# Start-up of the DLRM tower kernel: first-chunk tile preparation, MLP weight loading and the lag of the row sums

A Trainium2 kernel in raw Bass, reviewed for correctness before it was run.

## The reference

~~~python
import numpy as np
import jax
import jax.numpy as jnp
def _softmax(x, axis=-1):
    return jax.nn.softmax(x, axis=axis)
def _gelu(x):
    return jax.nn.gelu(x, approximate=True)
def _silu(x):
    return jax.nn.silu(x)
def _sigmoid(x):
    return jax.nn.sigmoid(x)
def _layernorm(x, axis=-1, eps=1e-05):
    m = jnp.mean(x, axis=axis, keepdims=True)
    v = jnp.var(x, axis=axis, keepdims=True)
    return (x - m) / jnp.sqrt(v + eps)
def _scatter_add(tgt, idx, src, axis=0):
    return tgt.at[idx].add(src)
def _segment_sum(src, seg, n):
    return jax.ops.segment_sum(src, seg, n)
kernel_name = 'mk_dlrm_tower_d1_rec_r8_b513ad'
def setup_inputs(seed: int=0):
    np.random.seed(seed)
    _w = jnp.asarray
    def _rec_inputs():
        import jax
        import jax.numpy as jnp
        _tk = jax.random.key(seed)
        dense_ctx = jax.random.normal(jax.random.fold_in(_tk, 190), (2048, 16), jnp.float32)
        ids = jnp.stack([jax.random.randint(jax.random.fold_in(_tk, 200 + f), (2048,), 0, v, jnp.int32) for f, v in enumerate([125000, 125000, 125000, 1000, 1000, 1250, 1250, 12500, 1250, 12500, 1250, 1250, 1250, 1250, 1000, 1000, 12500, 12500, 12500, 1000, 1250, 1250, 12500, 1250, 1250, 1000, 12500, 1250, 1250, 1000, 1000, 1000, 1000, 1000, 1250, 1250, 1000, 1000, 1250, 1000])], axis=1)
        tbl_0 = 0.05 * jax.random.normal(jax.random.fold_in(_tk, 500 + 0), (125000, 64), jnp.float32)
        tbl_1 = 0.05 * jax.random.normal(jax.random.fold_in(_tk, 500 + 1), (125000, 64), jnp.float32)
        tbl_2 = 0.05 * jax.random.normal(jax.random.fold_in(_tk, 500 + 2), (125000, 64), jnp.float32)
        tbl_3 = 0.05 * jax.random.normal(jax.random.fold_in(_tk, 500 + 3), (1000, 64), jnp.float32)
        tbl_4 = 0.05 * jax.random.normal(jax.random.fold_in(_tk, 500 + 4), (1000, 64), jnp.float32)
        tbl_5 = 0.05 * jax.random.normal(jax.random.fold_in(_tk, 500 + 5), (1250, 64), jnp.float32)
        tbl_6 = 0.05 * jax.random.normal(jax.random.fold_in(_tk, 500 + 6), (1250, 64), jnp.float32)
        tbl_7 = 0.05 * jax.random.normal(jax.random.fold_in(_tk, 500 + 7), (12500, 64), jnp.float32)
        tbl_8 = 0.05 * jax.random.normal(jax.random.fold_in(_tk, 500 + 8), (1250, 64), jnp.float32)
        tbl_9 = 0.05 * jax.random.normal(jax.random.fold_in(_tk, 500 + 9), (12500, 64), jnp.float32)
        tbl_10 = 0.05 * jax.random.normal(jax.random.fold_in(_tk, 500 + 10), (1250, 64), jnp.float32)
        tbl_11 = 0.05 * jax.random.normal(jax.random.fold_in(_tk, 500 + 11), (1250, 64), jnp.float32)
        tbl_12 = 0.05 * jax.random.normal(jax.random.fold_in(_tk, 500 + 12), (1250, 64), jnp.float32)
        tbl_13 = 0.05 * jax.random.normal(jax.random.fold_in(_tk, 500 + 13), (1250, 64), jnp.float32)
        tbl_14 = 0.05 * jax.random.normal(jax.random.fold_in(_tk, 500 + 14), (1000, 64), jnp.float32)
        tbl_15 = 0.05 * jax.random.normal(jax.random.fold_in(_tk, 500 + 15), (1000, 64), jnp.float32)
        tbl_16 = 0.05 * jax.random.normal(jax.random.fold_in(_tk, 500 + 16), (12500, 64), jnp.float32)
        tbl_17 = 0.05 * jax.random.normal(jax.random.fold_in(_tk, 500 + 17), (12500, 64), jnp.float32)
        tbl_18 = 0.05 * jax.random.normal(jax.random.fold_in(_tk, 500 + 18), (12500, 64), jnp.float32)
        tbl_19 = 0.05 * jax.random.normal(jax.random.fold_in(_tk, 500 + 19), (1000, 64), jnp.float32)
        tbl_20 = 0.05 * jax.random.normal(jax.random.fold_in(_tk, 500 + 20), (1250, 64), jnp.float32)
        tbl_21 = 0.05 * jax.random.normal(jax.random.fold_in(_tk, 500 + 21), (1250, 64), jnp.float32)
        tbl_22 = 0.05 * jax.random.normal(jax.random.fold_in(_tk, 500 + 22), (12500, 64), jnp.float32)
        tbl_23 = 0.05 * jax.random.normal(jax.random.fold_in(_tk, 500 + 23), (1250, 64), jnp.float32)
        tbl_24 = 0.05 * jax.random.normal(jax.random.fold_in(_tk, 500 + 24), (1250, 64), jnp.float32)
        tbl_25 = 0.05 * jax.random.normal(jax.random.fold_in(_tk, 500 + 25), (1000, 64), jnp.float32)
        tbl_26 = 0.05 * jax.random.normal(jax.random.fold_in(_tk, 500 + 26), (12500, 64), jnp.float32)
        tbl_27 = 0.05 * jax.random.normal(jax.random.fold_in(_tk, 500 + 27), (1250, 64), jnp.float32)
        tbl_28 = 0.05 * jax.random.normal(jax.random.fold_in(_tk, 500 + 28), (1250, 64), jnp.float32)
        tbl_29 = 0.05 * jax.random.normal(jax.random.fold_in(_tk, 500 + 29), (1000, 64), jnp.float32)
        tbl_30 = 0.05 * jax.random.normal(jax.random.fold_in(_tk, 500 + 30), (1000, 64), jnp.float32)
        tbl_31 = 0.05 * jax.random.normal(jax.random.fold_in(_tk, 500 + 31), (1000, 64), jnp.float32)
        tbl_32 = 0.05 * jax.random.normal(jax.random.fold_in(_tk, 500 + 32), (1000, 64), jnp.float32)
        tbl_33 = 0.05 * jax.random.normal(jax.random.fold_in(_tk, 500 + 33), (1000, 64), jnp.float32)
        tbl_34 = 0.05 * jax.random.normal(jax.random.fold_in(_tk, 500 + 34), (1250, 64), jnp.float32)
        tbl_35 = 0.05 * jax.random.normal(jax.random.fold_in(_tk, 500 + 35), (1250, 64), jnp.float32)
        tbl_36 = 0.05 * jax.random.normal(jax.random.fold_in(_tk, 500 + 36), (1000, 64), jnp.float32)
        tbl_37 = 0.05 * jax.random.normal(jax.random.fold_in(_tk, 500 + 37), (1000, 64), jnp.float32)
        tbl_38 = 0.05 * jax.random.normal(jax.random.fold_in(_tk, 500 + 38), (1250, 64), jnp.float32)
        tbl_39 = 0.05 * jax.random.normal(jax.random.fold_in(_tk, 500 + 39), (1000, 64), jnp.float32)
        _rk = jax.random.fold_in(_tk, 7)
        W_top1 = 0.0354441 * jax.random.normal(jax.random.fold_in(_tk, 801), (796, 512), jnp.float32)
        W_top2 = 0.0441942 * jax.random.normal(jax.random.fold_in(_tk, 802), (512, 256), jnp.float32)
        W_top3 = 0.0625 * jax.random.normal(jax.random.fold_in(_tk, 803), (256, 1), jnp.float32)
        b_top1 = jnp.zeros((512,), jnp.float32)
        b_top2 = jnp.zeros((256,), jnp.float32)
        return (dense_ctx, ids, tbl_0, tbl_1, tbl_2, tbl_3, tbl_4, tbl_5, tbl_6, tbl_7, tbl_8, tbl_9, tbl_10, tbl_11, tbl_12, tbl_13, tbl_14, tbl_15, tbl_16, tbl_17, tbl_18, tbl_19, tbl_20, tbl_21, tbl_22, tbl_23, tbl_24, tbl_25, tbl_26, tbl_27, tbl_28, tbl_29, tbl_30, tbl_31, tbl_32, tbl_33, tbl_34, tbl_35, tbl_36, tbl_37, tbl_38, tbl_39, W_top1, b_top1, W_top2, b_top2, W_top3)
    dense_ctx, ids, tbl_0, tbl_1, tbl_2, tbl_3, tbl_4, tbl_5, tbl_6, tbl_7, tbl_8, tbl_9, tbl_10, tbl_11, tbl_12, tbl_13, tbl_14, tbl_15, tbl_16, tbl_17, tbl_18, tbl_19, tbl_20, tbl_21, tbl_22, tbl_23, tbl_24, tbl_25, tbl_26, tbl_27, tbl_28, tbl_29, tbl_30, tbl_31, tbl_32, tbl_33, tbl_34, tbl_35, tbl_36, tbl_37, tbl_38, tbl_39, W_top1, b_top1, W_top2, b_top2, W_top3 = _rec_inputs()
    def _L0_rec_setup():
        import jax, jax.numpy as jnp
        import numpy as np
        B, N, E = (1024, 40, 64)
        P = N * (N - 1) // 2
        def _pair_indices(n):
            row, col = ([], [])
            for i in range(n - 1):
                for j in range(i + 1, n):
                    row.append(i)
                    col.append(j)
            return (np.asarray(row), np.asarray(col))
        key = jax.random.key(seed)
        k1, k2 = jax.random.split(key)
        inputs = jax.random.normal(k1, (B, N, E), dtype=jnp.float32)
        std = float(np.sqrt(2.0 / (E + E)))
        param = jax.random.normal(k2, (E, P, E), dtype=jnp.float32) * std
        return {'inputs': inputs, 'param': param}
    _L0_rec_all = _L0_rec_setup()
    _L0_rec_in = {k: v for k, v in _L0_rec_all.items() if k in ('param',)}
    del _L0_rec_all
    return {'dense_ctx': dense_ctx, 'ids': ids, 'tbl_0': tbl_0, 'tbl_1': tbl_1, 'tbl_2': tbl_2, 'tbl_3': tbl_3, 'tbl_4': tbl_4, 'tbl_5': tbl_5, 'tbl_6': tbl_6, 'tbl_7': tbl_7, 'tbl_8': tbl_8, 'tbl_9': tbl_9, 'tbl_10': tbl_10, 'tbl_11': tbl_11, 'tbl_12': tbl_12, 'tbl_13': tbl_13, 'tbl_14': tbl_14, 'tbl_15': tbl_15, 'tbl_16': tbl_16, 'tbl_17': tbl_17, 'tbl_18': tbl_18, 'tbl_19': tbl_19, 'tbl_20': tbl_20, 'tbl_21': tbl_21, 'tbl_22': tbl_22, 'tbl_23': tbl_23, 'tbl_24': tbl_24, 'tbl_25': tbl_25, 'tbl_26': tbl_26, 'tbl_27': tbl_27, 'tbl_28': tbl_28, 'tbl_29': tbl_29, 'tbl_30': tbl_30, 'tbl_31': tbl_31, 'tbl_32': tbl_32, 'tbl_33': tbl_33, 'tbl_34': tbl_34, 'tbl_35': tbl_35, 'tbl_36': tbl_36, 'tbl_37': tbl_37, 'tbl_38': tbl_38, 'tbl_39': tbl_39, 'W_top1': W_top1, 'b_top1': b_top1, 'W_top2': W_top2, 'b_top2': b_top2, 'W_top3': W_top3, 'L0_rec_param': _L0_rec_in['param']}
def reference(dense_ctx, ids, tbl_0, tbl_1, tbl_2, tbl_3, tbl_4, tbl_5, tbl_6, tbl_7, tbl_8, tbl_9, tbl_10, tbl_11, tbl_12, tbl_13, tbl_14, tbl_15, tbl_16, tbl_17, tbl_18, tbl_19, tbl_20, tbl_21, tbl_22, tbl_23, tbl_24, tbl_25, tbl_26, tbl_27, tbl_28, tbl_29, tbl_30, tbl_31, tbl_32, tbl_33, tbl_34, tbl_35, tbl_36, tbl_37, tbl_38, tbl_39, W_top1, b_top1, W_top2, b_top2, W_top3, L0_rec_param):
    import jax
    import jax.numpy as jnp
    def _L0_rec_ref(inputs, param):
        import jax, jax.numpy as jnp
        import numpy as np
        B, N, E = (1024, 40, 64)
        P = N * (N - 1) // 2
        def _pair_indices(n):
            row, col = ([], [])
            for i in range(n - 1):
                for j in range(i + 1, n):
                    row.append(i)
                    col.append(j)
            return (np.asarray(row), np.asarray(col))
        n = inputs.shape[1]
        rowidx, colidx = _pair_indices(n)
        p = inputs[:, rowidx]
        q = inputs[:, colidx]
        out = jnp.einsum('bie,fie,bif->bi', p, param, q)
        return out[:, None, :]
    e = jnp.stack([tbl_0[ids[:, 0]], tbl_1[ids[:, 1]], tbl_2[ids[:, 2]], tbl_3[ids[:, 3]], tbl_4[ids[:, 4]], tbl_5[ids[:, 5]], tbl_6[ids[:, 6]], tbl_7[ids[:, 7]], tbl_8[ids[:, 8]], tbl_9[ids[:, 9]], tbl_10[ids[:, 10]], tbl_11[ids[:, 11]], tbl_12[ids[:, 12]], tbl_13[ids[:, 13]], tbl_14[ids[:, 14]], tbl_15[ids[:, 15]], tbl_16[ids[:, 16]], tbl_17[ids[:, 17]], tbl_18[ids[:, 18]], tbl_19[ids[:, 19]], tbl_20[ids[:, 20]], tbl_21[ids[:, 21]], tbl_22[ids[:, 22]], tbl_23[ids[:, 23]], tbl_24[ids[:, 24]], tbl_25[ids[:, 25]], tbl_26[ids[:, 26]], tbl_27[ids[:, 27]], tbl_28[ids[:, 28]], tbl_29[ids[:, 29]], tbl_30[ids[:, 30]], tbl_31[ids[:, 31]], tbl_32[ids[:, 32]], tbl_33[ids[:, 33]], tbl_34[ids[:, 34]], tbl_35[ids[:, 35]], tbl_36[ids[:, 36]], tbl_37[ids[:, 37]], tbl_38[ids[:, 38]], tbl_39[ids[:, 39]]], axis=1)
    z = _L0_rec_ref(e, L0_rec_param)
    z = z.reshape(z.shape[0], -1)
    h = jnp.concatenate([z, dense_ctx], axis=1)
    h = jnp.maximum(h @ W_top1 + b_top1, 0.0)
    h = jnp.maximum(h @ W_top2 + b_top2, 0.0)
    y = h @ W_top3
    return y
_drawn_inputs = setup_inputs
def setup_inputs(seed=0):
    import zlib
    import numpy as np
    out = dict(_drawn_inputs(seed))
    spreads = {'b_top1': (0.0, 0.1), 'b_top2': (0.0, 0.1)}
    factors = {}
    for name, (base, spread) in spreads.items():
        noise = np.random.default_rng([zlib.crc32(name.encode()), seed]).standard_normal(out[name].shape)
        drawn = base * np.exp(spread * noise) if base else spread * noise
        out[name] = jnp.asarray(drawn.astype(out[name].dtype))
    for name, factor in factors.items():
        out[name] = (out[name] * factor).astype(out[name].dtype)
    return out
~~~

## The kernel before

This version passed the check below.

~~~python
from contextlib import ExitStack
import concourse.bass as bass
from concourse import mybir
F32 = mybir.dt.float32
F32R = mybir.dt.float32r
I32 = mybir.dt.int32
ALU = mybir.AluOpType
ACT = mybir.ActivationFunctionType
P = 128
E = 64
FIELDS = 40
BATCH = 2048
DENSE = 16
H1, H2 = 512, 256
TILES = FIELDS // 2
NB = 512
CHUNKS = BATCH // NB
BT = NB // P
UNITS = [(m, k) for m in range(TILES) for k in range(m + 1)]
NU = len(UNITS)
BLOCKS = [(u, jj, k == m) for u, (m, k) in enumerate(UNITS) for jj in ((0, 1) if k < m else (1,))]
NBLK = len(BLOCKS)
BLOCKS_OF = [[b for b, (v, _, _) in enumerate(BLOCKS) if v == u] for u in range(NU)]
IDX = FIELDS * BT
PIECE = 10
NPIECE = NBLK // PIECE
PW = PIECE * P
RAW_SLOTS, W_SLOTS = 2, 4
G_SLOTS = 10
Q_SLOTS = 5
T_SLOTS = 3
PROD_SLOTS = 10
LAG = 4
ZB = 64
ZT = -(-NBLK // ZB)
DENSE_ROW = 16
GROUPS = 4
SUMS = 2 * GROUPS
START = 1
HEAD_TILES = 4
HEAD_PIECES = 3
HEAD_GATHERS = 10
POOL_FROM = 9
LAST = NU - TILES
LAST_BLOCK = BLOCKS_OF[LAST][0]
HEAD_AT = [LAST + 6 + 3 * t for t in range(HEAD_TILES)]
SUB_DELAY = 2
def pair(i, j):
    return i * FIELDS - i * (i + 1) // 2 + j - i - 1
def z_row(b):
    t, v = divmod(b, ZB)
    return t, 32 * (v % GROUPS) + 2 * (v // GROUPS)
def first_unit(m):
    return m * (m + 1) // 2
def units_through_piece(n):
    return BLOCKS[PIECE * (n + 1) - 1][0] + 1 if n >= 0 else 0
def sums_before(u):
    return -(-(BLOCKS_OF[u][-1] + 1) // SUMS) * SUMS if u >= 0 else 0
def prep_step(m):
    return max(s for s in range(m) if m * m - s * s >= 9)
def prep_plan():
    transposes, splits = {}, {}
    for m in range(HEAD_TILES, TILES):
        s = prep_step(m)
        transposes.setdefault(first_unit(s), []).append(m)
        splits.setdefault(min(first_unit(s) + SUB_DELAY, first_unit(m)), []).append(m)
    return transposes, splits
def pool_plan():
    gather_time, lead, tower_time = 20, 10, 48
    needed = {m: prep_step(m) ** 2 for m in range(HEAD_TILES, TILES)}
    needed.update({TILES + t: LAST_BLOCK + 2 * (u - LAST) for t, u in enumerate(HEAD_AT)})
    needed.update({TILES + m: NBLK + tower_time + needed[m] for m in range(HEAD_TILES, HEAD_GATHERS)})
    tasks, start = [], float("inf")
    for m in reversed(range(HEAD_GATHERS, TILES + HEAD_GATHERS)):
        start = min(needed[m], start) - gather_time
        tasks.append((start - lead, "gather", m))
    for n in range(HEAD_PIECES, NPIECE):
        tasks.append((PIECE * (n - HEAD_PIECES) + 3, "split", n))
    return [(kind, n) for _, kind, n in sorted(tasks)]
def bilinear_tower(nc, tables, idx, dense_t, weights, w1z, b1c, w2p, b2c, w3c, out):
    prep_before, split_before = prep_plan()
    with ExitStack() as ctx:
        def sb(name, shape, dt=F32):
            return ctx.enter_context(nc.sbuf_tensor(name, shape, dt))
        def ps(name, shape):
            return ctx.enter_context(nc.psum_tensor(name, shape, F32))
        def sem(name):
            return ctx.enter_context(nc.semaphore(name))
        idx_now = sb("idx_now", [P, IDX], I32)
        rows = sb("rows", [P, G_SLOTS, BT, 2 * E])
        e_t = sb("e_t", [P, TILES, NB])
        q_even = sb("q_even", [P, Q_SLOTS, NB], F32R)
        q_odd = sb("q_odd", [P, Q_SLOTS, NB], F32R)
        w_raw = sb("w_raw", [P, RAW_SLOTS, PW])
        w_hi = sb("w_hi", [P, W_SLOTS, PW], F32R)
        w_lo = sb("w_lo", [P, W_SLOTS, PW], F32R)
        prod = sb("prod", [P, PROD_SLOTS, 2, NB])
        z_t = sb("z_t", [P, ZT, NB])
        w1 = sb("w1", [P, ZT, H1])
        w2 = sb("w2", [P, H1 // P, H2])
        w3 = sb("w3", [P, H2 // P])
        b1 = sb("b1", [P, H1 // P])
        b2 = sb("b2", [P, H2 // P])
        h1 = prod[:, 0:2, :, :].rearrange("p s a n -> p (s a) n")
        h2 = prod[:, 2, :, :]
        y = z_t[0:1, 0, :]
        dense = sb("dense", [DENSE, NB])
        ident = sb("ident", [P, P])
        strip = sb("strip", [P, 62])
        place = sb("place", [DENSE, 32])
        t_ps = [ps(f"t_ps{i}", [P, 2, NB]) for i in range(T_SLOTS)]
        z_ps = ps("z_ps", [P, NB])
        tr_ps = ps("tr_ps", [P, NB])
        consts = sem("consts")
        strip_written = sem("strip_written")
        idx_taken = sem("idx_taken")
        idx_in = sem("idx_in")
        mlp_in = sem("mlp_in")
        slot_reused = sem("slot_reused")
        gathered = [sem(f"gathered{i}") for i in range(G_SLOTS)]
        raw_in = [sem(f"raw_in{i}") for i in range(RAW_SLOTS)]
        dense_in = sem("dense_in")
        w_hi_ready = sem("w_hi_ready")
        w_lo_ready = sem("w_lo_ready")
        transposed = sem("transposed")
        q_hi_ready = sem("q_hi_ready")
        q_ready = sem("q_ready")
        t_ready = sem("t_ready")
        t_free = sem("t_free")
        summed = sem("summed")
        dense_placed = sem("dense_placed")
        z_copied = sem("z_copied")
        h1_ps = sem("h1_ps")
        h1_ready = sem("h1_ready")
        h2_ps = sem("h2_ps")
        h2_ready = sem("h2_ready")
        y_ps = sem("y_ps")
        y_ready = sem("y_ready")
        y_out = sem("y_out")
        block = ctx.enter_context(nc.Block())
        @block.sync
        def _(sp):
            def load_piece(c, n):
                cols = weights[:, (n % NPIECE) * PW:(n % NPIECE + 1) * PW]
                for half in range(2):
                    sp.dma_start(w_raw[E * half:E * half + E, n % RAW_SLOTS, :], cols).then_inc(
                        raw_in[n % RAW_SLOTS], 16)
            for n in range(RAW_SLOTS):
                load_piece(0, n)
            for dst, src in ((b1[:, :], b1c), (b2[:, :], b2c), (w3[:, :], w3c), (w2[:, :, :], w2p),
                             (w1[:, :, :], w1z)):
                sp.dma_start(dst, src).then_inc(mlp_in, 16)
            with sp.Fori(0, CHUNKS) as c:
                for n in range(RAW_SLOTS, NPIECE):
                    sp.wait_ge(w_lo_ready, c * NPIECE + n - RAW_SLOTS + 1)
                    load_piece(c, n)
                with sp.If(c < CHUNKS - 1):
                    for n in range(NPIECE, NPIECE + RAW_SLOTS):
                        sp.wait_ge(w_lo_ready, c * NPIECE + n - RAW_SLOTS + 1)
                        load_piece(c, n)
        @block.gpsimd
        def _(pool):
            pool.dma_start(idx_now[:, :], idx[:, 0:IDX]).then_inc(idx_in, 16)
            nc.gpsimd.memset(ident[:, :], 0.0).then_inc(consts, 1)
            nc.gpsimd.memset(place[:, :], 0.0).then_inc(consts, 1)
            pool.wait_ge(consts, 2)
            nc.gpsimd.affine_select(out=ident[:, :], in_=ident[:, :], compare_op=ALU.not_equal, fill=1.0,
                                    base=0, pattern=[[-1, P]], channel_multiplier=1).then_inc(consts, 1)
            nc.gpsimd.affine_select(out=place[:, :], in_=place[:, :], compare_op=ALU.not_equal, fill=1.0,
                                    base=DENSE_ROW, pattern=[[-1, 32]], channel_multiplier=1).then_inc(consts, 1)
            def gather(c, m, slot_taken):
                slot = m % G_SLOTS
                if slot_taken:
                    pool.wait_ge(transposed, c * TILES + m - G_SLOTS + 1)
                    pool.sem_inc(slot_reused, 1)
                for f in range(2):
                    for t in range(BT):
                        col = ((m % TILES) * 2 + f) * BT + t
                        nc.gpsimd.indirect_dma_start(
                            out=rows[:, slot, t, E * f:E * f + E], out_offset=None, in_=tables[(m % TILES) * 2 + f],
                            in_offset=bass.IndirectOffsetOnAxis(ap=idx_now[:, col:col + 1], axis=0),
                        ).then_inc(gathered[slot], 16)
            def split(c, n):
                if n in (HEAD_PIECES, POOL_FROM):
                    pool.wait_ge(w_lo_ready, c * NPIECE + n)
                pool.wait_ge(w_hi_ready, c * NPIECE + n + 1)
                nc.gpsimd.tensor_tensor(w_lo[:, n % W_SLOTS, :], w_raw[:, n % RAW_SLOTS, :],
                                        w_hi[:, n % W_SLOTS, :].bitcast(F32), ALU.subtract).then_inc(w_lo_ready, 1)
            plan = pool_plan()
            turn = plan.index(("gather", TILES))
            pool.wait_ge(idx_in, 16)
            for m in range(HEAD_GATHERS):
                gather(0, m, False)
            with pool.Fori(0, CHUNKS) as c:
                for at, (kind, n) in enumerate(plan):
                    if at == turn:
                        with pool.If(c < CHUNKS - 1):
                            for slot in range(G_SLOTS):
                                pool.wait_ge(gathered[slot], (c + 1) * (TILES // G_SLOTS) * 2 * BT * 16)
                            pool.dma_start(idx_now[:, :], idx[:, bass.ds(nc.s_assert_within(c + 1, 1, CHUNKS - 1) * IDX, IDX)]).then_inc(idx_in, 16)
                            pool.wait_ge(idx_in, (c + 2) * 16)
                            pool.sem_inc(idx_taken, 1)
                    if kind == "split" and n < POOL_FROM:
                        with pool.If(c > 0):
                            split(c, n)
                    elif kind == "split":
                        split(c, n)
                    elif n < TILES:
                        gather(c, n, n >= G_SLOTS)
                    else:
                        with pool.If(c < CHUNKS - 1):
                            gather(c, n, True)
        @block.scalar
        def _(act):
            def round_weights(c, n, slot_taken):
                act.wait_ge(raw_in[n % RAW_SLOTS], (c * (NPIECE // RAW_SLOTS) + n // RAW_SLOTS + 1) * 32)
                if slot_taken:
                    act.wait_ge(t_ready, START + c * NU + units_through_piece(n - W_SLOTS))
                nc.scalar.activation(w_hi[:, n % W_SLOTS, :], w_raw[:, n % RAW_SLOTS, :],
                                     ACT.Copy).then_inc(w_hi_ready, 1)
            def prepare(c, m, slot_taken):
                act.wait_ge(transposed, c * TILES + m + 1)
                if m >= TILES:
                    act.wait_ge(t_free, c * NU + (LAST + m - TILES) + 1 + T_SLOTS)
                tile, slot = m % TILES, m % Q_SLOTS
                nc.scalar.activation(e_t[:, tile, :], tr_ps[:, :], ACT.Copy)
                if slot_taken:
                    act.wait_ge(t_ready, START + c * NU + first_unit(m - Q_SLOTS + 1))
                nc.scalar.activation(q_even[0:E, slot, :], tr_ps[0:E, :], ACT.Copy)
                nc.scalar.activation(q_odd[E:P, slot, :], tr_ps[E:P, :], ACT.Copy).then_inc(q_hi_ready, 1)
            def copy_z(c, t):
                if t < ZT - 1:
                    act.wait_ge(summed, START + c * NBLK + (t + 1) * ZB)
                else:
                    act.wait_ge(dense_placed, START + c + 1)
                nc.scalar.activation(z_t[:, t, :], z_ps[:, :], ACT.Copy).then_inc(z_copied, 1)
            def tower(c):
                for h in range(H1 // P):
                    act.wait_ge(h1_ps, c * (H1 // P) + h + 1)
                    nc.scalar.activation(h1[:, h, :], t_ps[h // 2][:, h % 2, :], ACT.Relu,
                                         bias=b1[:, h:h + 1]).then_inc(h1_ready, 1)
                for h in range(H2 // P):
                    act.wait_ge(h2_ps, c * (H2 // P) + h + 1)
                    nc.scalar.activation(h2[:, h, :], t_ps[2][:, h, :], ACT.Relu,
                                         bias=b2[:, h:h + 1]).then_inc(h2_ready, 1)
                act.wait_ge(y_ps, c + 1)
                nc.scalar.activation(y, t_ps[2][0:1, 0, :], ACT.Copy).then_inc(y_ready, 1)
                act.wait_ge(y_ready, START + c + 1)
                act.dma_start(out[:, bass.ds(c * NB, NB)], y).then_inc(y_out, 16)
                act.wait_ge(y_out, (c + 1) * 16)
            act.sem_inc(z_copied, START)
            act.sem_inc(y_ready, START)
            for n in range(HEAD_PIECES):
                round_weights(0, n, False)
            for m in range(HEAD_TILES):
                prepare(0, m, False)
            act.wait_ge(mlp_in, 5 * 16)
            with act.Fori(0, CHUNKS) as c:
                act.wait_ge(dense_placed, START + c)
                act.dma_start(dense[:, :], dense_t[:, bass.ds(c * NB, NB)]).then_inc(dense_in, 16)
                for u, (m, k) in enumerate(UNITS):
                    for tile in prep_before.get(u, ()):
                        prepare(c, tile, tile >= Q_SLOTS)
                    if u in HEAD_AT:
                        with act.If(c < CHUNKS - 1):
                            prepare(c, TILES + HEAD_AT.index(u), True)
                    for b in BLOCKS_OF[u]:
                        if b % PIECE == 0:
                            n = b // PIECE + HEAD_PIECES
                            if n < NPIECE:
                                round_weights(c, n, True)
                            elif n < NPIECE + HEAD_PIECES - 1:
                                with act.If(c < CHUNKS - 1):
                                    round_weights(c, n, True)
                    for b in BLOCKS_OF[max(u - LAG - 1, 0)]:
                        if u > LAG and b % ZB == ZB - 1:
                            copy_z(c, b // ZB)
                copy_z(c, ZT - 1)
                with act.If(c < CHUNKS - 1):
                    round_weights(c, NPIECE + HEAD_PIECES - 1, True)
                tower(c)
        @block.vector
        def _(dve):
            dve.sem_inc(t_free, T_SLOTS)
            nc.vector.memset(strip[:, :], 0.0).then_inc(strip_written, 1)
            dve.wait_ge(strip_written, 1)
            nc.vector.memset(strip[0:E, 30:31], 1.0).then_inc(strip_written, 1)
            nc.vector.memset(strip[E:P, 31:32], 1.0).then_inc(strip_written, 1)
            def remainders(c, m):
                tile, slot = m % TILES, m % Q_SLOTS
                dve.wait_ge(q_hi_ready, c * TILES + m + 1)
                nc.vector.tensor_tensor(q_even[E:P, slot, :], e_t[0:E, tile, :],
                                        q_even[0:E, slot, :].bitcast(F32), ALU.subtract)
                nc.vector.tensor_tensor(q_odd[0:E, slot, :], e_t[E:P, tile, :],
                                        q_odd[E:P, slot, :].bitcast(F32), ALU.subtract).then_inc(q_ready, 1)
            def split(c, n):
                dve.wait_ge(w_hi_ready, c * NPIECE + n + 1)
                nc.vector.tensor_tensor(w_lo[:, n % W_SLOTS, :], w_raw[:, n % RAW_SLOTS, :],
                                        w_hi[:, n % W_SLOTS, :].bitcast(F32), ALU.subtract).then_inc(w_lo_ready, 1)
            for n in range(HEAD_PIECES):
                split(0, n)
            for m in range(HEAD_TILES):
                remainders(0, m)
            with dve.Fori(0, CHUNKS) as c:
                for u, (m, k) in enumerate(UNITS):
                    for tile in split_before.get(u, ()):
                        remainders(c, tile)
                    for b in BLOCKS_OF[u]:
                        n = b // PIECE + HEAD_PIECES
                        if b % PIECE == PIECE - 2 and n < POOL_FROM:
                            with dve.If(c < 1):
                                split(c, n)
                    dve.wait_ge(t_ready, START + c * NU + u + 1)
                    dve.wait_ge(summed, START + c * NBLK + sums_before(u - PROD_SLOTS))
                    dst, src = prod[:, u % PROD_SLOTS, :, :], t_ps[u % T_SLOTS]
                    if k < m:
                        nc.vector.tensor_tensor(dst, src[:, :, :],
                                                e_t[:, k, :].unsqueeze(1).broadcast_to([P, 2, NB]),
                                                ALU.mult).then_inc(t_free, 1)
                    else:
                        nc.vector.tensor_tensor(dst[0:E, 1, :], src[0:E, 1, :], e_t[0:E, k, :],
                                                ALU.mult).then_inc(t_free, 1)
                with dve.If(c < CHUNKS - 1):
                    dve.wait_ge(w_lo_ready, (c + 1) * NPIECE)
                    for n in range(NPIECE, NPIECE + HEAD_PIECES - 1):
                        split(c, n)
                    for m in range(TILES, TILES + HEAD_TILES):
                        remainders(c, m)
                    split(c, NPIECE + HEAD_PIECES - 1)
        @block.tensor
        def _(pe):
            for s in (t_ready, summed, dense_placed):
                pe.sem_inc(s, START)
            pe.wait_ge(consts, 4)
            pe.wait_ge(strip_written, 3)
            def transpose_tile(c, m, ps_taken):
                slot = m % G_SLOTS
                pe.wait_ge(gathered[slot], (c * (TILES // G_SLOTS) + m // G_SLOTS + 1) * 2 * BT * 16)
                if ps_taken:
                    pe.wait_ge(q_hi_ready, c * TILES + m)
                for t in range(BT):
                    last = nc.tensor.transpose(tr_ps[:, P * t:P * t + P], rows[:, slot, t, :], ident[:, :])
                last.then_inc(transposed, 1)
            def bilinear(c, u):
                m, k = UNITS[u]
                if k == 0:
                    pe.wait_ge(q_ready, c * TILES + m + 1)
                pe.wait_ge(t_free, c * NU + u + 1)
                if u == 2:
                    pe.wait_ge(y_ready, START + c)
                for b in BLOCKS_OF[u]:
                    _, jj, _ = BLOCKS[b]
                    n, o = b // PIECE, b % PIECE * P
                    if b % PIECE == 0:
                        pe.wait_ge(w_lo_ready, c * NPIECE + n + 1)
                    q = (q_even, q_odd)[jj][:, m % Q_SLOTS, :]
                    dst = t_ps[u % T_SLOTS][:, jj, :]
                    nc.tensor.matmul(dst, w_hi[:, n % W_SLOTS, o:o + P], q, start=True, stop=False)
                    last = nc.tensor.matmul(dst, w_lo[:, n % W_SLOTS, o:o + P], q, start=False, stop=True)
                last.then_inc(t_ready, 1)
            def sum_group(c, first):
                group = list(range(first, first + SUMS))
                if BLOCKS[first][2]:
                    group[:2] = first + 1, first
                if first % ZB == 0:
                    pe.wait_ge(z_copied, START + c * ZT + first // ZB)
                pe.wait_ge(t_free, c * NU + BLOCKS[first + SUMS - 1][0] + 1 + T_SLOTS)
                for b in group:
                    last = sum_halves(b)
                last.then_inc(summed, SUMS)
            def sum_halves(b):
                u, jj, half = BLOCKS[b]
                t, v = divmod(b, ZB)
                g, r = v % GROUPS, v // GROUPS
                last_block = min(NBLK, (t + 1) * ZB) - 1
                K = E if half else P
                dense_follows = t == ZT - 1 and g == 0
                return nc.tensor.matmul(z_ps[32 * g:32 * g + 32, :], strip[0:K, 30 - 2 * r:62 - 2 * r],
                                        prod[0:K, u % PROD_SLOTS, jj, :], start=r == 0,
                                        stop=b > last_block - GROUPS and not dense_follows)
            def tower(c):
                nc.tensor.matmul(z_ps[0:32, :], place[:, :], dense[:, :], start=False, stop=True).then_inc(
                    dense_placed, 1)
                for t in range(ZT):
                    pe.wait_ge(z_copied, START + c * ZT + t + 1)
                    for h in range(H1 // P):
                        last = nc.tensor.matmul(t_ps[h // 2][:, h % 2, :], w1[:, t, P * h:P * h + P], z_t[:, t, :],
                                                start=t == 0, stop=t == ZT - 1)
                        if t == ZT - 1:
                            last.then_inc(h1_ps, 1)
                for k in range(H1 // P):
                    pe.wait_ge(h1_ready, c * (H1 // P) + k + 1)
                    for h in range(H2 // P):
                        last = nc.tensor.matmul(t_ps[2][:, h, :], w2[:, k, P * h:P * h + P], h1[:, k, :],
                                                start=k == 0, stop=k == H1 // P - 1)
                        if k == H1 // P - 1:
                            last.then_inc(h2_ps, 1)
                for k in range(H2 // P):
                    pe.wait_ge(h2_ready, c * (H2 // P) + k + 1)
                    last = nc.tensor.matmul(t_ps[2][0:1, 0, :], w3[:, k:k + 1], h2[:, k, :],
                                            start=k == 0, stop=k == H2 // P - 1)
                last.then_inc(y_ps, 1)
            for m in range(HEAD_TILES):
                transpose_tile(0, m, m > 0)
            pe.wait_ge(mlp_in, 5 * 16)
            with pe.Fori(0, CHUNKS) as c:
                done = 0
                for u in range(NU):
                    for tile in prep_before.get(u, ()):
                        transpose_tile(c, tile, True)
                    if u in HEAD_AT:
                        with pe.If(c < CHUNKS - 1):
                            transpose_tile(c, TILES + HEAD_AT.index(u), True)
                    bilinear(c, u)
                    while done < NBLK and BLOCKS[done + SUMS - 1][0] <= u - LAG:
                        sum_group(c, done)
                        done += SUMS
                pe.wait_ge(dense_in, (c + 1) * 16)
                for b in range(done, NBLK, SUMS):
                    sum_group(c, b)
                tower(c)
def kernel(**inputs):
    import numpy as np
    import concourse.bacc as bacc
    from concourse.bass_utils import run_bass_kernel_spmd
    tables = [np.ascontiguousarray(inputs[f"tbl_{f}"]) for f in range(FIELDS)]
    ids = np.asarray(inputs["ids"]).reshape(CHUNKS, BT, P, FIELDS)
    idx = np.ascontiguousarray(ids.transpose(2, 0, 3, 1).reshape(P, CHUNKS * IDX))
    order = []
    for u, jj, half in BLOCKS:
        m, k = UNITS[u]
        j = 2 * m + jj
        order += [pair(2 * k, j), pair(2 * k, j) if half else pair(2 * k + 1, j)]
    weights = np.ascontiguousarray(np.asarray(inputs["L0_rec_param"])[:, order, :].reshape(E, NBLK * P))
    w_top1 = np.asarray(inputs["W_top1"])
    w1z = np.zeros((ZT, P, H1), w_top1.dtype)
    for b, (u, jj, half) in enumerate(BLOCKS):
        t, r = z_row(b)
        w1z[t, r] = w_top1[order[2 * b]]
        if not half:
            w1z[t, r + 1] = w_top1[order[2 * b + 1]]
    w1z[ZT - 1, DENSE_ROW:DENSE_ROW + DENSE] = w_top1[FIELDS * (FIELDS - 1) // 2:]
    arrays = {
        "idx": idx,
        "dense_t": np.ascontiguousarray(np.asarray(inputs["dense_ctx"]).T),
        "weights": weights,
        "w1z": np.ascontiguousarray(w1z.transpose(1, 0, 2)),
        "b1c": np.ascontiguousarray(np.asarray(inputs["b_top1"]).reshape(H1 // P, P).T),
        "w2p": np.ascontiguousarray(np.asarray(inputs["W_top2"]).reshape(H1 // P, P, H2).transpose(1, 0, 2)),
        "b2c": np.ascontiguousarray(np.asarray(inputs["b_top2"]).reshape(H2 // P, P).T),
        "w3c": np.ascontiguousarray(np.asarray(inputs["W_top3"]).reshape(H2 // P, P).T),
    }
    nc = bacc.Bacc("TRN2", target_bir_lowering=False, num_devices=1)
    def dram(name, a):
        return nc.dram_tensor(name, a.shape, mybir.dt.from_np(a.dtype), kind="ExternalInput").ap()
    table_aps = [dram(f"tbl_{f}", a) for f, a in enumerate(tables)]
    aps = {name: dram(name, a) for name, a in arrays.items()}
    out = nc.dram_tensor("y_out_dram", (1, BATCH), F32, kind="ExternalOutput").ap()
    bilinear_tower(nc, table_aps, aps["idx"], aps["dense_t"], aps["weights"], aps["w1z"], aps["b1c"], aps["w2p"],
                   aps["b2c"], aps["w3c"], out)
    arrays.update({f"tbl_{f}": a for f, a in enumerate(tables)})
    r = run_bass_kernel_spmd(nc, [arrays], core_ids=[0])
    return r.results[0]["y_out_dram"].reshape(BATCH, 1)
~~~

## The change

The change shortens the time before the first bilinear matmul. Only tile 0 is transposed, rounded and split ahead of the chunk loop; tiles 1 to 3 of the first chunk are prepared inside the loop, each just before the first unit that needs it. The five MLP weight and bias loads move behind weight piece 15 of the first chunk, and the tensor and scalar engines wait for them only at the tower. The row sums follow the products by three units instead of four, and tile 4 is prepared one tile row later.

~~~diff
--- before.py
+++ after.py
@@ -29,17 +29,18 @@
 G_SLOTS = 10
 Q_SLOTS = 5
 T_SLOTS = 3
 PROD_SLOTS = 10
-LAG = 4
+LAG = 3
 ZB = 64
 ZT = -(-NBLK // ZB)
 DENSE_ROW = 16
 GROUPS = 4
 SUMS = 2 * GROUPS
 START = 1
 HEAD_TILES = 4
 HEAD_PIECES = 3
+TOWER_AT = 15
 HEAD_GATHERS = 10
 POOL_FROM = 9
 LAST = NU - TILES
 LAST_BLOCK = BLOCKS_OF[LAST][0]
@@ -56,9 +57,9 @@
     return BLOCKS[PIECE * (n + 1) - 1][0] + 1 if n >= 0 else 0
 def sums_before(u):
     return -(-(BLOCKS_OF[u][-1] + 1) // SUMS) * SUMS if u >= 0 else 0
 def prep_step(m):
-    return max(s for s in range(m) if m * m - s * s >= 9)
+    return max(s for s in range(m) if m * m - s * s >= 7)
 def prep_plan():
     transposes, splits = {}, {}
     for m in range(HEAD_TILES, TILES):
         s = prep_step(m)
@@ -146,15 +147,17 @@
                     sp.dma_start(w_raw[E * half:E * half + E, n % RAW_SLOTS, :], cols).then_inc(
                         raw_in[n % RAW_SLOTS], 16)
             for n in range(RAW_SLOTS):
                 load_piece(0, n)
-            for dst, src in ((b1[:, :], b1c), (b2[:, :], b2c), (w3[:, :], w3c), (w2[:, :, :], w2p),
-                             (w1[:, :, :], w1z)):
-                sp.dma_start(dst, src).then_inc(mlp_in, 16)
             with sp.Fori(0, CHUNKS) as c:
                 for n in range(RAW_SLOTS, NPIECE):
                     sp.wait_ge(w_lo_ready, c * NPIECE + n - RAW_SLOTS + 1)
                     load_piece(c, n)
+                    if n == TOWER_AT:
+                        with sp.If(c < 1):
+                            for dst, src in ((b1[:, :], b1c), (b2[:, :], b2c), (w3[:, :], w3c),
+                                             (w2[:, :, :], w2p), (w1[:, :, :], w1z)):
+                                sp.dma_start(dst, src).then_inc(mlp_in, 16)
                 with sp.If(c < CHUNKS - 1):
                     for n in range(NPIECE, NPIECE + RAW_SLOTS):
                         sp.wait_ge(w_lo_ready, c * NPIECE + n - RAW_SLOTS + 1)
                         load_piece(c, n)
@@ -234,8 +237,9 @@
                 else:
                     act.wait_ge(dense_placed, START + c + 1)
                 nc.scalar.activation(z_t[:, t, :], z_ps[:, :], ACT.Copy).then_inc(z_copied, 1)
             def tower(c):
+                act.wait_ge(mlp_in, 5 * 16)
                 for h in range(H1 // P):
                     act.wait_ge(h1_ps, c * (H1 // P) + h + 1)
                     nc.scalar.activation(h1[:, h, :], t_ps[h // 2][:, h % 2, :], ACT.Relu,
                                          bias=b1[:, h:h + 1]).then_inc(h1_ready, 1)
@@ -251,15 +255,16 @@
             act.sem_inc(z_copied, START)
             act.sem_inc(y_ready, START)
             for n in range(HEAD_PIECES):
                 round_weights(0, n, False)
-            for m in range(HEAD_TILES):
-                prepare(0, m, False)
-            act.wait_ge(mlp_in, 5 * 16)
+            prepare(0, 0, False)
             with act.Fori(0, CHUNKS) as c:
                 act.wait_ge(dense_placed, START + c)
                 act.dma_start(dense[:, :], dense_t[:, bass.ds(c * NB, NB)]).then_inc(dense_in, 16)
                 for u, (m, k) in enumerate(UNITS):
+                    if k == 0 and 0 < m < HEAD_TILES:
+                        with act.If(c < 1):
+                            prepare(c, m, False)
                     for tile in prep_before.get(u, ()):
                         prepare(c, tile, tile >= Q_SLOTS)
                     if u in HEAD_AT:
                         with act.If(c < CHUNKS - 1):
@@ -298,12 +303,14 @@
                 nc.vector.tensor_tensor(w_lo[:, n % W_SLOTS, :], w_raw[:, n % RAW_SLOTS, :],
                                         w_hi[:, n % W_SLOTS, :].bitcast(F32), ALU.subtract).then_inc(w_lo_ready, 1)
             for n in range(HEAD_PIECES):
                 split(0, n)
-            for m in range(HEAD_TILES):
-                remainders(0, m)
+            remainders(0, 0)
             with dve.Fori(0, CHUNKS) as c:
                 for u, (m, k) in enumerate(UNITS):
+                    if k == 0 and 0 < m < HEAD_TILES:
+                        with dve.If(c < 1):
+                            remainders(c, m)
                     for tile in split_before.get(u, ()):
                         remainders(c, tile)
                     for b in BLOCKS_OF[u]:
                         n = b // PIECE + HEAD_PIECES
@@ -399,14 +406,15 @@
                     pe.wait_ge(h2_ready, c * (H2 // P) + k + 1)
                     last = nc.tensor.matmul(t_ps[2][0:1, 0, :], w3[:, k:k + 1], h2[:, k, :],
                                             start=k == 0, stop=k == H2 // P - 1)
                 last.then_inc(y_ps, 1)
-            for m in range(HEAD_TILES):
-                transpose_tile(0, m, m > 0)
-            pe.wait_ge(mlp_in, 5 * 16)
+            transpose_tile(0, 0, False)
             with pe.Fori(0, CHUNKS) as c:
                 done = 0
-                for u in range(NU):
+                for u, (m, k) in enumerate(UNITS):
+                    if k == 0 and 0 < m < HEAD_TILES:
+                        with pe.If(c < 1):
+                            transpose_tile(c, m, True)
                     for tile in prep_before.get(u, ()):
                         transpose_tile(c, tile, True)
                     if u in HEAD_AT:
                         with pe.If(c < CHUNKS - 1):
@@ -414,8 +422,9 @@
                     bilinear(c, u)
                     while done < NBLK and BLOCKS[done + SUMS - 1][0] <= u - LAG:
                         sum_group(c, done)
                         done += SUMS
+                pe.wait_ge(mlp_in, 5 * 16)
                 pe.wait_ge(dense_in, (c + 1) * 16)
                 for b in range(done, NBLK, SUMS):
                     sum_group(c, b)
                 tower(c)
~~~

## The check

The check is the build for the chip, then a run in the instruction-level simulator with its race detector on. The run must end, and the outputs must be finite and agree with the reference within bounds. The ways it can end:

A. it passes
B. a data race: two accesses to the same memory (SBUF, PSUM or DRAM) that nothing orders, a PSUM bank conflict among them
C. a semaphore race: a wait that different increments can meet, or an increment or clear that is not ordered with a wait and can change what the wait sees
D. deadlock or hang: instructions wait on each other for ever, whether the build finds the cycle, the simulator stops, or the run times out
E. NaN or inf turns up in an output or on the way
F. wrong values: finite, but they differ from the reference by more than the check allows
G. a read of memory that was never written or still holds another tile's data, or an access out of bounds
H. the build refuses the kernel: no space, an operand or instruction that the hardware rules do not allow, or a check of the builder such as low-precision accumulation
I. the chip stops the program with an error

## The review, before the run

Constants: NU = 210, NBLK = 400, NPIECE = 40, ZT = 7, four trips.

**Tile preparation order (riskiest).** Only m = 4 changes in `prep_step`, from step 2 to 3 (16 − 9 = 7). Its transpose moves to unit 6 and its remainders to unit 8. Tile 5 stays at unit 10.
- In trip 0, `transpose_tile(c, m, True)` runs at units 1, 3 and 6. The new `If` stands before `prep_before`, so unit 6 does tile 3, then tile 4.
- ACT uses the same order, so `transposed` and `q_hi_ready` count tiles 0, 1, 2, 3, 4 in sequence. DVE does tile 3 at unit 6 and tile 4 at unit 8, so `q_ready` does too.
- Later trips skip the `If`. Their tiles 0 to 3 come from `HEAD_AT` in the trip before, so the counts start at 20c + 4.

**tr_ps reuse.** Tile 4 directly follows tile 3. `pe.wait_ge(q_hi_ready, c * TILES + m)` asks for 4, which is the last ACT copy of tile 3. Tile 1 asks for 1. Safe.

**Cycles at unit 6, trip 0.**
- ACT runs prepare 3, prepare 4, then `round_weights(0, 4)`, which waits for `t_ready` ≥ 8, so for unit 6 itself.
- PE's unit 6 needs `q_hi_ready` ≥ 4, `q_ready` ≥ 4 and `t_free` ≥ 7. ACT reaches both prepares before the rounding. DVE reaches `remainders(0, 3)` once units 0 to 5 are done. No cycle.
- At unit 0 ACT waits for raw piece 3, which needs `w_lo_ready` ≥ 2. DVE's splits before the loop give it.

**q and e_t slots.** Tiles 1 to 4 of trip 0 are first uses. In later trips tile 4 takes slot 4 from tile 19. ACT has by then passed `h1_ps` of the previous tower, after every bilinear read and every DVE read of tile 4 of `e_t` in that trip. DVE reads `e_t[:, k]` only after the `q_hi_ready` wait in `remainders` for that tile.

**LAG = 3.** After unit u, PE sums groups whose last unit is at most u − 3.
- The group waits for `t_free` of at most c·210 + u + 1, exactly what `bilinear` already waited for.
- DVE's slot wait for unit u needs a group ending no later than about unit u − 6, summed by about u − 3. That is looser than before.
- `copy_z` moves with LAG. Block 63 is in unit 35: summed at PE unit 38, copied at ACT unit 39. The next group overwrites `z_ps` only after `z_copied`. Block 383 is in unit 201, copied at unit 205, inside the loop. Group 384 to 391 is summed at unit 208, after that copy.
- `done` ends at 392, leaving one group for the tail. The grouping and the order of additions are unchanged.

**MLP loads.** SP issues them in trip 0 after piece 15, which needs only `w_lo_ready` ≥ 14. Five DMAs give 80. PE waits for 80 before the tower reads `w1`, `w2` and `w3`; `act.wait_ge(mlp_in, 5 * 16)` precedes the `b1` and `b2` reads. No partial count is used, and nothing rewrites these buffers. Later trips find 80 already there.

**Pool.** `needed[24]` rises from 452 to 457, but the running start is 412, so the task list is identical. Gather 14 waits for tile 4's transpose, now at unit 6. It stands after split 16, long past that point.

**Other buffers.** `prod` used as `h1` and `h2`, `y` in `z_t`, `t_ps[2]` behind `y_ready`, `dense` and the weight slots keep their waits. PSUM still takes 6 + 1 + 1 = 8 banks.

**Build and shapes.** The new `If(c < 1)` blocks copy a form already used on DVE. Pool already holds more `If` blocks than any engine has now. `m` and `k` in the PE loop shadow nothing used afterwards. Operands and dtypes are unchanged.

The least trustworthy place is unit 6 of trip 0, where PE, ACT and DVE hand over two tiles and a weight piece. Worked through, it resolves.

A 0.91, B 0.025, C 0.01, D 0.03, E 0.003, F 0.007, G 0.005, H 0.008, I 0.002

Forecast: A

## The result

The version passed the check.

## Which parts matter

Each of these was run through the same check:

- the change without its part at lines 150 to 157 (from `for dst, src in ((b1[:, :], b1c), (b2[:, :], b2c), (w3[:, :], w3c), (w`) of the kernel before: passed the check
- the change without its part at lines 238 to 257 (from `for h in range(H1 // P):`) of the kernel before: deadlocked ("DeadlockException: Deadlock detected! / simulate(): machine quiescent with 6 timeline(s) still parked — deadlock: /   core 0 I-1398: parked on SemWait { wait: SyncWait { sync_type: semaphore, id: 104, ant_name: Some("mlp_in"), wait_mode: sem_ge_imm, wait_value: Some(80), wait_reg: None }, receive_overhead_ns: 4 }")
- the change without its part at lines 403 to 418 (from `for m in range(HEAD_TILES):`) of the kernel before: deadlocked ("DeadlockException: Deadlock detected! / simulate(): machine quiescent with 8 timeline(s) still parked — deadlock: /   core 0 I-1441: parked on SemWait { wait: SyncWait { sync_type: semaphore, id: 121, ant_name: Some("transposed"), wait_mode: sem_ge_reg, wait_value: None, wait_reg: Some("Activation_tmp_1437") }, receive_overhead_ns: 8 }")

## Why

**MLP loads against the waits on `mlp_in`.** SP now issues the five loads inside its loop, after piece 15. That piece waits for `w_lo_ready` ≥ 0·40 + 15 − 2 + 1 = 14. The 14th piece is n = 13, which ACT rounds at block 100 after waiting for the t_ready of units 0 to 54 in `round_weights(c, n, True)`. The loads therefore need PE, ACT, DVE and Pool to be well inside trip 0.

The change keeps this open by moving both consumers' waits. ACT has `act.wait_ge(mlp_in, 5 * 16)` at the top of `tower`, and PE has `pe.wait_ge(mlp_in, 5 * 16)` after its unit loop. Five loads of 16 make 80, so the wait means all five have completed.

Two runs show what happens when one wait stays before the loop:

- **Without lines 238 to 257**, ACT keeps its early wait, and the run stops on `mlp_in` with value 80. In code order, ACT does its four prepares and then waits. `round_weights` for piece 3 comes later, in ACT's loop. DVE's `split` of piece 3, at block 8 in unit 5, waits for that rounding. SP at piece 5 needs `w_lo_ready` ≥ 4, so it waits for that split and never reaches piece 15.
- **Without lines 403 to 418**, PE keeps its early wait. DVE's unit 0 waits for `t_ready` ≥ 2; before its loop PE gives it START = 1, and the next increment comes from `bilinear` in the loop. DVE's split of piece 3 comes after unit 0, so SP again stops at piece 5. The printed wait is on `transposed`, with a register value. By the code this is ACT at unit 6 of trip 0: its prepare of tile 4 needs 5, and PE has made four transposes. ACT is a victim here; the cycle is PE, SP and DVE.

The run without lines 150 to 157, with the loads back before the loop, passed. The later loads are therefore not needed for correctness. What they change for correctness is that the position of the two waits now matters.

**`tr_ps` and tile order.** PE, ACT and DVE carry the same `If(c < 1)` at units 1, 3 and 6, and it stands before `prep_before` or `split_before`. At unit 6, PE and ACT do tile 3 and then tile 4, so `transposed` and `q_hi_ready` still count tiles in order. `pe.wait_ge(q_hi_ready, c * TILES + m)` holds the tile 4 transpose until ACT's last copy of tile 3. For tiles 1 to 3 earlier units already imply the wait: `bilinear` at units 0, 1 and 3 waits for `q_ready` of the tile before, which DVE raises after waiting for that tile's `q_hi_ready`. No unit stands between tiles 3 and 4, so without its wait the tile 4 transpose could overwrite `tr_ps` under ACT's reads (not run).

**Row sums at lag 3.** The constant drives both PE's sums and ACT's copies. Block 63 lies in unit 35; PE sums it at unit 38 and ACT copies it at unit 39. The next group waits for `z_copied`. If the two engines used different lags, the order of copies against other ACT work would have to be proved again (not run).

**What is not settled.** No run isolates `LAG`, the new threshold in `prep_step`, the DVE part, or ACT's in-loop prepares. Their safety rests on the passing run and on the counts above.

## On a chip

Whether the shorter start-up gains time on a chip is not shown by anything printed. The PSUM page of the Trainium skill says that hardware does not arbitrate two engines on one bank and quadrant but raises an error. On a chip the reuse of `tr_ps` therefore depends on the `q_hi_ready` waits in the code, which the simulator's race detector accepted.

## The review in hindsight

The forecast was right. The deciding step was the count of tiles through units 1, 3 and 6, together with the note that PE and ACT wait for 80 just before the tower.

There is one real gap. The paragraph on MLP loads says that SP issues them after piece 15, "which needs only `w_lo_ready` ≥ 14". It checks that the data arrive before their readers, but not that those 14 increments can happen without any engine first waiting on `mlp_in`. The closing fact is that the diff deletes both old waits ahead of the loops, on ACT and on PE. The review never says so.

It named unit 6 of trip 0 as the place of least trust. The two runs that deadlocked point instead at where the `mlp_in` waits stand; by the code, unit 6 is a downstream stop in both, for PE (on `q_ready`) in the first and for ACT in the second.

## What to carry to other kernels

When a load moves later in its issuing engine's program, list every wait on its semaphore and check that none stands before work the issuing engine needs in order to reach the load. Here either old wait, left before its loop, deadlocked the kernel, while leaving the load early was harmless. The wait printed in a deadlock message can be a victim: place each engine's stop in code order before naming the cycle.
